# Start-up and phase-boundary overlap in the two-layer LoRA kernel: buffer placement, program order and waits

A Trainium2 kernel in raw Bass, reviewed for correctness before it was run.

## The reference

~~~python
import numpy as np
import jax
import jax.numpy as jnp
def _softmax(x, axis=-1):
    return jax.nn.softmax(x, axis=axis)
def _gelu(x):
    return jax.nn.gelu(x, approximate=True)
def _silu(x):
    return jax.nn.silu(x)
def _sigmoid(x):
    return jax.nn.sigmoid(x)
def _layernorm(x, axis=-1, eps=1e-05):
    m = jnp.mean(x, axis=axis, keepdims=True)
    v = jnp.var(x, axis=axis, keepdims=True)
    return (x - m) / jnp.sqrt(v + eps)
def _scatter_add(tgt, idx, src, axis=0):
    return tgt.at[idx].add(src)
def _segment_sum(src, seg, n):
    return jax.ops.segment_sum(src, seg, n)
kernel_name = 'mk_cond_resid_d2_seqx_r4_ffe75e'
def setup_inputs(seed: int=0):
    np.random.seed(seed)
    _w = jnp.asarray
    def _rec_inputs():
        import jax
        import jax.numpy as jnp
        _rk = jax.random.key(seed)
        x = -0.000125 + 0.9999 * jax.random.normal(jax.random.fold_in(_rk, 1), (8, 256, 1024), jnp.float32)
        _lenS = 256 - jax.random.randint(jax.random.fold_in(_rk, 7), (8,), 0, max(1, 256 // 4) + 1, jnp.int32)
        _lenS2 = 256 - jax.random.randint(jax.random.fold_in(_rk, 8), (8,), 0, max(1, 256 // 4) + 1, jnp.int32)
        itok_B_0_2 = jax.random.randint(jax.random.fold_in(_rk, 11), (8,), 0, 3, jnp.int32)
        itok_B_0_23 = jax.random.randint(jax.random.fold_in(_rk, 12), (8,), 0, 24, jnp.int32)
        return (x, itok_B_0_2, itok_B_0_23)
    x, itok_B_0_2, itok_B_0_23 = _rec_inputs()
    def _L0_cond_setup():
        import jax, jax.numpy as jnp
        import numpy as np
        B, S, D_IN, D_OUT = (4, 512, 1024, 1024)
        R, NUM_LABELERS = (32, 5)
        LORA_SCALING = 16 / 32
        key = jax.random.key(seed)
        k1, k2, k3, k4, k5 = jax.random.split(key, 5)
        x = jax.random.normal(k1, (B, S, D_IN), dtype=jnp.float32)
        labeler_index = jax.random.randint(k2, (B,), 0, NUM_LABELERS, dtype=jnp.int64)
        W = jax.random.normal(k3, (D_OUT, D_IN), dtype=jnp.float32) * 0.02
        lora_A = jax.random.normal(k4, (NUM_LABELERS, D_IN, R), dtype=jnp.float32) * 0.02
        lora_B_w = jax.random.normal(k5, (D_OUT, R), dtype=jnp.float32) * 0.02
        return {'x': x, 'labeler_index': labeler_index, 'W': W, 'lora_A': lora_A, 'lora_B_w': lora_B_w}
    _L0_cond_all = _L0_cond_setup()
    _L0_cond_in = {k: v for k, v in _L0_cond_all.items() if k in ('W', 'lora_A', 'lora_B_w')}
    del _L0_cond_all
    def _L1_cond_setup():
        import jax, jax.numpy as jnp
        import numpy as np
        R = 16
        ALPHA = 32
        SCALING = ALPHA / R
        SLOTS = 32
        IN_F = 1024
        OUT_F = 1024
        B, T = (8, 256)
        key = jax.random.key(seed)
        k1, k2, k3, k4, k5, k6 = jax.random.split(key, 6)
        x = jax.random.normal(k1, (B, T, IN_F), dtype=jnp.float32)
        adapter_mapping = jax.random.randint(k2, (B,), 0, SLOTS, dtype=jnp.int32)
        W = jax.random.normal(k3, (OUT_F, IN_F), dtype=jnp.float32) * 0.02
        b = jax.random.normal(k4, (OUT_F,), dtype=jnp.float32) * 0.02
        lora_As = jax.random.normal(k5, (SLOTS, IN_F, R), dtype=jnp.float32) * 0.02
        lora_Bs = jax.random.normal(k6, (SLOTS, R, OUT_F), dtype=jnp.float32) * 0.02
        return {'x': x, 'adapter_mapping': adapter_mapping, 'W': W, 'b': b, 'lora_As': lora_As, 'lora_Bs': lora_Bs}
    _L1_cond_all = _L1_cond_setup()
    _L1_cond_in = {k: v for k, v in _L1_cond_all.items() if k in ('W', 'b', 'lora_As', 'lora_Bs')}
    del _L1_cond_all
    return {'x': x, 'itok_B_0_2': itok_B_0_2, 'itok_B_0_23': itok_B_0_23, 'L0_cond_W': _L0_cond_in['W'], 'L0_cond_lora_A': _L0_cond_in['lora_A'], 'L0_cond_lora_B_w': _L0_cond_in['lora_B_w'], 'L1_cond_W': _L1_cond_in['W'], 'L1_cond_b': _L1_cond_in['b'], 'L1_cond_lora_As': _L1_cond_in['lora_As'], 'L1_cond_lora_Bs': _L1_cond_in['lora_Bs']}
def reference(x, itok_B_0_2, itok_B_0_23, L0_cond_W, L0_cond_lora_A, L0_cond_lora_B_w, L1_cond_W, L1_cond_b, L1_cond_lora_As, L1_cond_lora_Bs):
    import jax
    import jax.numpy as jnp
    def _L0_cond_ref(x, labeler_index, W, lora_A, lora_B_w):
        import jax, jax.numpy as jnp
        import numpy as np
        B, S, D_IN, D_OUT = (4, 512, 1024, 1024)
        R, NUM_LABELERS = (32, 5)
        LORA_SCALING = 16 / 32
        base = jnp.einsum('bsi,oi->bso', x, W)
        labelers_A = lora_A[labeler_index]
        low = jnp.einsum('bsi,bir->bsr', x, labelers_A)
        delta = jnp.einsum('bsr,or->bso', low, lora_B_w) * LORA_SCALING
        return base + delta
    def _L1_cond_ref(x, adapter_mapping, W, b, lora_As, lora_Bs):
        import jax, jax.numpy as jnp
        import numpy as np
        R = 16
        ALPHA = 32
        SCALING = ALPHA / R
        SLOTS = 32
        IN_F = 1024
        OUT_F = 1024
        B, T = (8, 256)
        base_out = jnp.einsum('bti,oi->bto', x, W) + b
        A = lora_As[adapter_mapping]
        Bm = lora_Bs[adapter_mapping]
        lora_h = jnp.einsum('bti,bir->btr', x, A)
        lora_out = jnp.einsum('btr,bro->bto', lora_h, Bm)
        return base_out + lora_out * SCALING
    x = x + _L0_cond_ref(x, itok_B_0_2, L0_cond_W, L0_cond_lora_A, L0_cond_lora_B_w)
    x = x + _L1_cond_ref(x, itok_B_0_23, L1_cond_W, L1_cond_b, L1_cond_lora_As, L1_cond_lora_Bs)
    return x
_drawn_inputs = setup_inputs
def setup_inputs(seed=0):
    import zlib
    import numpy as np
    out = dict(_drawn_inputs(seed))
    spreads = {}
    factors = {'L1_cond_b': 5.047}
    for name, (base, spread) in spreads.items():
        noise = np.random.default_rng([zlib.crc32(name.encode()), seed]).standard_normal(out[name].shape)
        drawn = base * np.exp(spread * noise) if base else spread * noise
        out[name] = jnp.asarray(drawn.astype(out[name].dtype))
    for name, factor in factors.items():
        out[name] = (out[name] * factor).astype(out[name].dtype)
    return out
~~~

## The kernel before

This version passed the check below.

~~~python
from contextlib import ExitStack
import concourse.bass as bass
from concourse import mybir
ACT = mybir.ActivationFunctionType
ALU = mybir.AluOpType
BF16 = mybir.dt.bfloat16
F32 = mybir.dt.float32
F32R = mybir.dt.float32r
I32 = mybir.dt.int32
B, T, D, RA, RB, NL, NS = 8, 256, 1024, 32, 16, 5, 32
S0, S1 = 0.5, 2.0
K = D // 128
NT = B * 2
U = RA + RB
CH = 280
MBW = 512 + 2 * U
RW = 2 * D + U
NWARM = 8
class Order:
    def __init__(self, names):
        self.names = list(names)
        self.at = {n: i + 1 for i, n in enumerate(self.names)}
        assert len(self.at) == len(self.names)
def split_pieces(m):
    return [(0, 256), (256, 512), (512, 1024)] if m == 0 else [(0, 1024)]
def early_loads():
    out = []
    for m in range(K):
        out.append(("C0", m, 0))
        for p in range(len(split_pieces(m))):
            out.append(("A", m, p))
        if m == 2:
            out.append(("B0", 0, 0))
        if m == 4:
            out.append(("A1", 0, 0))
        if m >= 4:
            out.append(("C1", 2 * (m - 4), 0))
            out.append(("C1", 2 * (m - 4) + 1, 0))
    out.append(("B1", 0, 0))
    return out
def lora_kernel(nc, xT, w0, w1T, la, lb, las, lbs, bias, i0, i1, out):
    LOADS = early_loads()
    pe_names = (
        [("P1", i) for i in range(K)] + [("GT", c) for c in range(3)] + [("BP", c) for c in range(2)]
        + [("TR", j) for j in range(2)] + [("TB", g, c) for g in range(2) for c in range(2)]
        + [("P2s", m) for m in range(K - 1)] + [("P2", i) for i in range(K)]
    )
    for t in range(NT):
        pe_names += [("U", t), ("UT", t), ("Z1", t), ("Z2", t)]
    pe_at = Order(pe_names).at
    act_prog, dve_prog = [], []
    for kind, m, p in LOADS:
        if kind == "A":
            lo, hi = split_pieces(m)[p]
            if lo <= 128 * m < hi:
                dve_prog.append(("I", kind, m))
        if (kind == "C0" and m < 4) or (kind == "C1" and m >= 4):
            dve_prog.append(("I", kind, m))
        act_prog.append(("H", kind, m, p))
        if kind == "B0":
            act_prog.append(("ZB",))
        dve_prog.append(("L", kind, m, p))
        if kind == "B0":
            dve_prog.append(("LB",))
    for i in range(K):
        act_prog.append(("MH", 0, i))
        dve_prog.append(("ML", 0, i))
    dve_prog += [("TM",)]
    act_prog += [("TMH",), ("GTS", 0), ("GTS", 1)]
    dve_prog += [("TML",), ("GTS", 2)]
    for c in range(2):
        act_prog.append(("BT", c))
        dve_prog.append(("BR", c))
    act_prog += [("BQ", 1), ("BQ", 2), ("BQ", 3)]
    for j in range(2):
        act_prog.append(("GH", j))
        dve_prog.append(("GL", j))
    for g in range(2):
        for c in range(2):
            dve_prog.append(("RG", g, c))
    for g in range(2):
        act_prog.append(("RH", g))
        dve_prog.append(("RL", g))
    act_prog.append(("bH",))
    dve_prog.append(("bL",))
    for h in range(2):
        act_prog.append(("xH", 0, h))
        dve_prog.append(("xL", 0, h))
    def slots(b):
        act_prog.extend([("aH", b), ("gH", b)])
        dve_prog.extend([("aL", b), ("gL", b)])
    slots(0)
    slots(1)
    for i in range(K):
        act_prog.append(("MH", 1, i))
        dve_prog.append(("ML", 1, i))
    for t in range(NT):
        b, h = divmod(t, 2)
        act_prog += [("UH", t), ("ST", t)]
        dve_prog += [("UL", t)]
        if b + 1 < B:
            act_prog.append(("xH", b + 1, h))
            dve_prog.append(("xL", b + 1, h))
            if h == 0 and b >= 1:
                slots(b + 1)
        dve_prog += [("zU", t), ("zO", t)]
        act_prog += [("zF", t)]
        if t == NT - 1:
            dve_prog.append(("zG", t))
    act_at, dve_at = Order(act_prog).at, Order(dve_prog).at
    P2BANK = [3, 4, 1, 2, 5, 6, 7, 0]
    SETS = [(3, 4, 1), (2, 5, 6)]
    TBANK = [7, 0]
    ctx = ExitStack()
    with ctx:
        sem = lambda n: ctx.enter_context(nc.semaphore(n))
        base = -(-nc.sbuf_base // 64) * 64
        arena = ctx.enter_context(nc.sbuf_tensor("arena", [128, (nc.sbuf_usable_end - base) // 4 - 16], F32))
        used = [0]
        def at(name, shape, dt, offset):
            return nc.alloc_sbuf_tensor_at(name, [128] + shape, dt, offset=base + offset)
        def region(size):
            o = used[0]
            used[0] += size
            return o
        ABLK, CBLK = 2144 * 4, 4096
        oA = region(K * ABLK)
        oC1 = region(K * CBLK)
        oCM = region(2 * K * MBW * 4)
        oMA = region(2 * K * 512 * 4)
        oRG = region(16384)
        oB1 = region(8192)
        oGHL = region(8192)
        oS = region(3072)
        oID = region(512)
        oMK = region(64)
        oUS = region(1024)
        assert base + used[0] <= nc.sbuf_usable_end
        A = at("A", [K, 2144], F32R, oA)
        C1 = at("C1", [K, 2, 512], F32R, oC1)
        C0 = at("C0", [K, 2, 512], F32R, oCM)
        MB = at("MB", [2, K, MBW], F32R, oCM)
        gts = at("gts", [D], F32, oCM + 32768)
        ZB = at("ZB", [K, 64], F32R, oCM + 32768 + 4096)
        Rg = at("Rg", [2, D], F32, oCM)
        Brep = at("Brep", [D], F32, oCM + 8192)
        Bt = at("Bt", [D], F32, oCM + 12288)
        braw = at("braw", [D], F32, oCM + 16384)
        bHL = at("bHL", [2, D], F32R, oCM + 20480)
        MA = at("MA", [2, K, 512], F32R, oMA)
        rawA = [at(f"rawA{i}", [D], F32, oMA + 4096 * i) for i in range(4)]
        rawC = [at(f"rawC{i}", [512], F32, oMA + 16384 + 2048 * i) for i in range(4)]
        rawB0 = at("rawB0", [K, RA], F32, oMA + 24576)
        rawA1 = at("rawA1", [B, K, RB], F32, oMA + 25600)
        RG = at("RG", [2, 2, D], F32R, oRG)
        A1 = at("A1", [2, K, B * RB], F32R, oRG)
        rawB1 = at("rawB1", [D], F32, oRG + 8192)
        B1 = at("B1", [2, D], F32R, oB1)
        G = at("G", [2, K, B * RB], F32R, oGHL)
        warm = at("warm", [512], BF16, oGHL)
        Tm = at("Tm", [B, RA], F32, oS)
        THL = at("THL", [2, B, RA], F32R, oS + 1024)
        rawA0 = [at(f"rawA0{i}", [K, RA], F32, oS + 1024 * i) for i in range(2)]
        ST = [at(f"ST{i}", [128], F32R, oS + 2048 + 512 * i) for i in range(2)]
        ident = at("ident", [128], F32, oID)
        mask = at("mask", [B], F32, oMK)
        US = [at(f"US{i}", [128], F32R, oUS + 512 * i) for i in range(2)]
        XHL = [at(f"XHL{i}", [2, K, T], F32R, oA + ABLK * 3 * i) for i in range(2)]
        xraw = [at(f"xraw{i}", [K, T], F32, oA + ABLK * (3 * i + 2)) for i in range(2)]
        zo = [at(f"zo{i}", [D], F32, oA + ABLK * 6 + 4096 * i) for i in range(4)]
        R = [at(f"R{i}", [RW], F32R, oC1 + CBLK * 3 * i) for i in range(2)]
        bank = [ctx.enter_context(nc.psum_tensor(f"bank{i}", [128, 512], F32)) for i in range(8)]
        s_pe, s_act, s_dve = sem("s_pe"), sem("s_act"), sem("s_dve")
        s_pool = sem("s_pool")
        d_A = [sem(f"d_A{i}") for i in range(4)]
        d_A0p = [sem(f"d_A0p{i}") for i in range(3)]
        d_C = [sem(f"d_C{i}") for i in range(4)]
        d_B0, d_A1, d_B1, d_bias = sem("d_lb"), sem("d_las"), sem("d_lbs"), sem("d_bias")
        d_x = [sem(f"d_x{i}") for i in range(2)]
        d_a0 = [sem(f"d_a0{i}") for i in range(2)]
        d_R = [sem(f"d_R{i}") for i in range(2)]
        d_z = [sem(f"d_z{i}") for i in range(4)]
        pool_at = Order(["warm", "id0", "ident", "mk0", "mk1", "mask", "zb", "us0", "us1", "R0", "R1"]).at
        c_index = {}
        for kind, m, _ in LOADS:
            if kind in ("C0", "C1"):
                c_index[kind, m] = len(c_index)
        c_order = sorted(c_index, key=c_index.get)
        def last_a(m):
            return len(split_pieces(m)) - 1
        R_DMAS = {b: (80 if b < 2 else 64) for b in range(B)}
        def r_ready(b):
            return sum(R_DMAS[c] for c in range(b % 2, b + 1, 2))
        block = ctx.enter_context(nc.Block())
        @block.gpsimd
        def _(eng):
            eng.memset(warm[:, :], 0.0).then_inc(s_pool, 1)
            eng.memset(ident[:, :], 0.0).then_inc(s_pool, 1)
            eng.wait_ge(s_pool, pool_at["id0"])
            eng.affine_select(out=ident[:, :], in_=ident[:, :], compare_op=ALU.not_equal, fill=1.0, base=0,
                              pattern=[[-1, 128]], channel_multiplier=1).then_inc(s_pool, 1)
            eng.memset(mask[:, :], S0).then_inc(s_pool, 1)
            eng.wait_ge(s_pool, pool_at["mk0"])
            eng.affine_select(out=mask[:, :], in_=mask[:, :], compare_op=ALU.is_ge, fill=0.0, base=0,
                              pattern=[[-RB, B]], channel_multiplier=1).then_inc(s_pool, 1)
            eng.wait_ge(s_pool, pool_at["mk1"])
            eng.affine_select(out=mask[:, :], in_=mask[:, :], compare_op=ALU.is_ge, fill=0.0, base=RB - 1,
                              pattern=[[RB, B]], channel_multiplier=-1).then_inc(s_pool, 1)
            eng.memset(ZB[:, :, 0:RA].bitcast(F32), 0.0).then_inc(s_pool, 1)
            for i in range(2):
                eng.memset(US[i][:, 0:U].bitcast(F32), 0.0)
                eng.memset(US[i][:, U:U + 1].bitcast(F32), 1.0)
                eng.memset(US[i][:, U + 1:128].bitcast(F32), 0.0).then_inc(s_pool, 1)
            for i in range(2):
                eng.wait_ge(s_pe, pe_at["P2s", 3 * i + 2])
                eng.memset(R[i][:, :].bitcast(F32), 0.0).then_inc(s_pool, 1)
        @block.sync
        def _(eng):
            def load(kind, m, p):
                if kind == "A":
                    lo, hi = split_pieces(m)[p]
                    if m >= 4:
                        eng.wait_ge(s_dve, dve_at["L", "A", m - 4, last_a(m - 4)])
                    s = d_A0p[p] if m == 0 else d_A[m % 4]
                    eng.dma_start(rawA[m % 4][:, lo:hi], w0[128 * m:128 * (m + 1), lo:hi]).then_inc(s, 16)
                elif kind in ("C0", "C1"):
                    n = c_index[kind, m]
                    if n >= 4:
                        k0, m0 = c_order[n - 4]
                        eng.wait_ge(s_dve, dve_at["L", k0, m0, 0])
                    o = 512 * (kind == "C1")
                    eng.dma_start(rawC[n % 4][:, :], w1T[128 * m:128 * (m + 1), o:o + 512]).then_inc(d_C[n % 4], 16)
                elif kind == "B0":
                    eng.dma_start(rawB0[:, :, :], lb).then_inc(d_B0, 16)
                elif kind == "A1":
                    for b in range(B):
                        eng.dma_start(rawA1[:, b, :, :], las[bass.ds(ia1[b], 1), :, :, :].rearrange(
                            "o p k r -> p (o k) r")).then_inc(d_A1, 16)
                elif kind == "B1":
                    for b in range(B):
                        eng.dma_start(rawB1[RB * b:RB * (b + 1), :], lbs[bass.ds(ia1[b], 1), :, :].rearrange(
                            "o r n -> (o r) n")).then_inc(d_B1, 16)
            ia0, ia1 = [], []
            for n, (kind, m, p) in enumerate(LOADS):
                if kind == "A1":
                    for b in range(B):
                        ia1.append(eng.value_load(i1[0:1, b:b + 1], min_val=0, max_val=NS - 1))
                load(kind, m, p)
            for b in range(B):
                ia0.append(eng.value_load(i0[0:1, b:b + 1], min_val=0, max_val=NL - 1))
            def load_a0(b):
                if b >= 2:
                    eng.wait_ge(s_dve, dve_at["aL", b - 2])
                eng.dma_start(rawA0[b % 2][:, :, :], la[bass.ds(ia0[b], 1), :, :, :].rearrange(
                    "o p k r -> p (o k) r")).then_inc(d_a0[b % 2], 16)
            def load_x(b):
                if b >= 2:
                    eng.wait_ge(s_dve, dve_at["xL", b - 2, 1])
                eng.dma_start(xraw[b % 2][:, :, :], xT[b]).then_inc(d_x[b % 2], 16)
            def load_r(b):
                g, q = divmod(b, 4)
                s = d_R[b % 2]
                def move(o, i):
                    eng.dma_start(o.bitcast(F32), i.bitcast(F32)).then_inc(s, 16)
                if b < 2:
                    eng.wait_ge(s_pool, pool_at[f"R{b}"])
                    move(R[b % 2][48:49, 0:2 * D], bHL[0:1, :, :].rearrange("p a n -> p (a n)"))
                else:
                    eng.wait_ge(s_pe, pe_at["Z2", 2 * (b - 2) + 1])
                u = RG[32 * q:32 * q + 32, g, :, :]
                v = B1[RB * b:RB * (b + 1), :, :]
                move(R[b % 2][0:32, 0:2 * D], u.rearrange("p a n -> p (a n)"))
                move(R[b % 2][64:96, 0:D], u[:, 0, :])
                move(R[b % 2][32:48, 0:2 * D], v.rearrange("p a n -> p (a n)"))
                move(R[b % 2][96:112, 0:D], v[:, 0, :])
            def store(t):
                if t < NT - 1:
                    eng.wait_ge(s_act, act_at["zF", t])
                    eng.wait_ge(s_dve, dve_at["zO", t])
                    eng.dma_start(out[128 * t:128 * (t + 1), :], zo[t % 4][:, :]).then_inc(d_z[t % 4], 16)
                else:
                    eng.wait_ge(s_dve, dve_at["zO", t])
                    eng.dma_start(out[128 * t:128 * (t + 1), 512:D], zo[t % 4][:, 512:D]).then_inc(d_z[t % 4], 16)
                    eng.wait_ge(s_act, act_at["zF", t])
                    eng.wait_ge(s_dve, dve_at["zG", t])
                    eng.dma_start(out[128 * t:128 * (t + 1), 0:512], zo[t % 4][:, 0:512]).then_inc(d_z[t % 4], 16)
            eng.wait_ge(s_pe, pe_at["BP", 1])
            eng.dma_start(braw[0:1, :], bias).then_inc(d_bias, 16)
            eng.wait_ge(s_pe, pe_at["TB", 1, 1])
            load_a0(0)
            load_a0(1)
            eng.wait_ge(s_pe, pe_at["P2s", 2])
            load_x(0)
            eng.wait_ge(s_act, act_at["bH",])
            eng.wait_ge(s_dve, dve_at["bL",])
            load_r(0)
            eng.wait_ge(s_pe, pe_at["P2s", 5])
            load_x(1)
            load_r(1)
            for t in range(NT):
                b, h = divmod(t, 2)
                if t >= 1:
                    store(t - 1)
                if h == 0 and b >= 1 and b + 1 < B:
                    load_r(b + 1)
                if h == 0 and b + 2 < B:
                    load_a0(b + 2)
                    load_x(b + 2)
            store(NT - 1)
            for i in range(4):
                eng.wait_ge(d_z[i], 16 * (NT // 4 + (i == (NT - 1) % 4)))
        def parts(kind, m, p):
            if kind == "A":
                lo, hi = split_pieces(m)[p]
                s, v = (d_A0p[p], 16) if m == 0 else (d_A[m % 4], 16 * (m // 4 + (m % 4 != 0)))
                return rawA[m % 4][:, lo:hi], A[:, m, lo:hi], A[:, m, 1088 + lo:1088 + hi], s, v
            if kind in ("C0", "C1"):
                n = c_index[kind, m]
                c = C0 if kind == "C0" else C1
                return rawC[n % 4][:, :], c[:, m, 0, :], c[:, m, 1, :], d_C[n % 4], 16 * (n // 4 + 1)
            if kind == "B0":
                return rawB0[:, :, :], A[:, :, D:D + RA], A[:, :, D + RA:D + 2 * RA], d_B0, 16
            if kind == "A1":
                h, l = (A1[:, x, :, :].rearrange("p k (b r) -> p b k r", b=B) for x in range(2))
                return rawA1[:, :, :, :], h, l, d_A1, 16 * B
            return rawB1[:, :], B1[:, 0, :], B1[:, 1, :], d_B1, 16 * B
        def slot(b, x):
            o = 0 if b % 2 == 0 else U + 512
            return MB[:, x, :, o:o + RA], MB[:, x, :, o + RA:o + U]
        def u_cols(t):
            o = 0 if (t // 2) % 2 == 0 else CH - U
            return slice(o, o + U)
        def z_cols(t):
            if (t // 2) % 2 == 0:
                return slice(U, CH), slice(512, 744), slice(744, D)
            return slice(0, CH - U), slice(792, D), slice(512, 792)
        @block.scalar
        def _(eng):
            def copy(o, i, scale=1.0):
                return eng.activation(o, i, ACT.Copy, scale=scale)
            for op in act_prog:
                k = op[0]
                if k == "H":
                    _, kind, m, p = op
                    raw, h, _, s, v = parts(kind, m, p)
                    eng.wait_ge(s, v)
                    if ("I", kind, m) in dve_at:
                        lo, hi = split_pieces(m)[p] if kind == "A" else (0, 512)
                        if kind != "A" or lo <= 128 * m < hi:
                            eng.wait_ge(s_dve, dve_at["I", kind, m])
                    ins = copy(h, raw, S1 if kind == "B1" else 1.0)
                elif k == "ZB":
                    eng.wait_ge(s_pool, pool_at["zb"])
                    ins = copy(ZB[:, :, RA:2 * RA], rawB0[:, :, :])
                elif k == "MH":
                    _, c, i = op
                    if c == 0:
                        eng.wait_ge(s_pe, pe_at["P1", i])
                        if i == 0:
                            eng.wait_ge(s_dve, dve_at["L", *LOADS[-1]])
                        ins = copy(MA[:, 0, i, :], bank[i][:, :])
                    else:
                        eng.wait_ge(s_pe, pe_at["P2", i])
                        ins = copy(MB[:, 0, i, U:U + 512], bank[P2BANK[i]][:, :])
                elif k == "TMH":
                    eng.wait_ge(s_dve, dve_at["TM",])
                    ins = copy(THL[:, 0, :, :], Tm[:, :, :])
                elif k == "GTS":
                    c = op[1]
                    eng.wait_ge(s_pe, pe_at["GT", c])
                    ins = copy(gts[:, 352 * c:352 * (c + 1)], bank[c][:, 0:352])
                elif k == "BT":
                    c = op[1]
                    eng.wait_ge(s_pe, pe_at["BP", 1])
                    ins = copy(Bt[0:32, 512 * c:512 * (c + 1)], bank[3 + c][32:64, :], S0)
                elif k == "BQ":
                    q = op[1]
                    eng.wait_ge(s_dve, dve_at["BR", 1])
                    ins = copy(Brep[32 * q:32 * q + 32, :], Brep[0:32, :])
                elif k == "GH":
                    j = op[1]
                    eng.wait_ge(s_pe, pe_at["TR", j])
                    ins = copy(G[:, 0, 4 * j:4 * j + 4, :].rearrange("p k n -> p (k n)"), bank[1 + j][:, :])
                elif k == "RH":
                    g = op[1]
                    eng.wait_ge(s_dve, dve_at["RG", g, 1])
                    ins = copy(RG[:, g, 0, :], Rg[:, g, :])
                elif k == "bH":
                    eng.wait_ge(d_bias, 16)
                    ins = copy(bHL[0:1, 0, :], braw[0:1, :])
                elif k == "xH":
                    _, b, h = op
                    if h == 0:
                        eng.wait_ge(d_x[b % 2], 16 * (b // 2 + 1))
                    if b >= 2:
                        eng.wait_ge(s_pe, pe_at["Z2", 2 * (b - 2) + h])
                    elif b == 1:
                        eng.wait_ge(s_pe, pe_at["P2s", 4])
                    ins = copy(XHL[b % 2][:, 0, :, 128 * h:128 * (h + 1)], xraw[b % 2][:, :, 128 * h:128 * (h + 1)])
                elif k == "aH":
                    b = op[1]
                    eng.wait_ge(d_a0[b % 2], 16 * (b // 2 + 1))
                    if b >= 2:
                        eng.wait_ge(s_pe, pe_at["U", 2 * (b - 2) + 1])
                    else:
                        eng.wait_ge(d_R[0], r_ready(0))
                        eng.wait_ge(d_R[1], r_ready(1))
                        eng.wait_ge(s_dve, dve_at["RL", 1])
                    ins = copy(slot(b, 0)[0], rawA0[b % 2][:, :, :])
                elif k == "gH":
                    b = op[1]
                    ins = copy(slot(b, 0)[1], G[:, 0, :, RB * b:RB * (b + 1)].bitcast(F32))
                elif k == "UH":
                    t = op[1]
                    eng.wait_ge(s_pe, pe_at["U", t])
                    if t >= 2:
                        eng.wait_ge(s_pe, pe_at["UT", t - 2])
                    elif t == 0:
                        eng.wait_ge(s_pool, pool_at["us1"])
                    ins = copy(US[t % 2][:, 0:U], bank[SETS[t % 2][0]][:, u_cols(t)])
                elif k == "ST":
                    t = op[1]
                    eng.wait_ge(s_pe, pe_at["UT", t])
                    if t >= 2:
                        eng.wait_ge(s_pe, pe_at["Z2", t - 2])
                    ins = copy(ST[t % 2][:, :], bank[TBANK[t % 2]][:, 0:128])
                elif k == "zF":
                    t = op[1]
                    eng.wait_ge(s_pe, pe_at["Z2", t])
                    if t >= 4:
                        eng.wait_ge(d_z[t % 4], 16 * (t // 4))
                    w = 256 if t == NT - 1 else 512
                    ins = copy(zo[t % 4][:, 0:w], bank[SETS[t % 2][2]][:, 0:w])
                ins.then_inc(s_act, 1)
        @block.vector
        def _(eng):
            def rest(o, i, h):
                return eng.tensor_tensor(o, i, h.bitcast(F32), ALU.subtract)
            eye = ident[:, :]
            for op in dve_prog:
                k = op[0]
                if k == "I":
                    _, kind, m = op
                    p = 0
                    if kind == "A":
                        p = [n for n, (lo, hi) in enumerate(split_pieces(m)) if lo <= 128 * m < hi][0]
                    raw, _, _, s, v = parts(kind, m, p)
                    o = (128 * m - (split_pieces(m)[p][0] if kind == "A" else 0)) % (D if kind == "A" else 512)
                    eng.wait_ge(s, v)
                    eng.wait_ge(s_pool, pool_at["ident"])
                    ins = eng.tensor_tensor(raw[:, o:o + 128], raw[:, o:o + 128], eye, ALU.add)
                elif k == "L":
                    _, kind, m, p = op
                    raw, h, l, s, v = parts(kind, m, p)
                    eng.wait_ge(s_act, act_at["H", kind, m, p])
                    if kind == "B1":
                        ins = eng.scalar_tensor_tensor(out=l, in0=raw, scalar=S1, in1=h.bitcast(F32),
                                                       op0=ALU.mult, op1=ALU.subtract)
                    else:
                        ins = rest(l, raw, h)
                elif k == "LB":
                    ins = rest(A[:, :, 1088 + D:1088 + D + RA], rawB0[:, :, :], A[:, :, D:D + RA])
                elif k == "ML":
                    _, c, i = op
                    eng.wait_ge(s_act, act_at["MH", c, i])
                    if c == 0:
                        ins = rest(MA[:, 1, i, :], bank[i][:, :], MA[:, 0, i, :])
                    else:
                        ins = rest(MB[:, 1, i, U:U + 512], bank[P2BANK[i]][:, :], MB[:, 0, i, U:U + 512])
                elif k == "TM":
                    eng.wait_ge(s_pe, pe_at["GT", 2])
                    eng.wait_ge(s_pool, pool_at["mask"])
                    ins = eng.tensor_tensor(Tm[:, :, :], bank[2][:, 320:352].unsqueeze(1).to_broadcast([128, B, RA]),
                                            mask[:, :].unsqueeze(2).to_broadcast([128, B, RA]), ALU.mult)
                elif k == "TML":
                    eng.wait_ge(s_act, act_at["TMH",])
                    ins = rest(THL[:, 1, :, :], Tm[:, :, :], THL[:, 0, :, :])
                elif k == "GTS":
                    ins = eng.tensor_copy(gts[:, 704:D], bank[2][:, 0:320])
                elif k == "BR":
                    c = op[1]
                    eng.wait_ge(s_act, act_at["BT", c])
                    ins = eng.scalar_tensor_tensor(out=Brep[0:32, 512 * c:512 * (c + 1)], in0=bank[3 + c][0:32, :],
                                                   scalar=S0, in1=Bt[0:32, 512 * c:512 * (c + 1)],
                                                   op0=ALU.mult, op1=ALU.add)
                elif k == "GL":
                    j = op[1]
                    eng.wait_ge(s_act, act_at["GH", j])
                    v = [G[:, x, 4 * j:4 * j + 4, :].rearrange("p k n -> p (k n)") for x in range(2)]
                    ins = rest(v[1], bank[1 + j][:, :], v[0])
                elif k == "RG":
                    _, g, c = op
                    eng.wait_ge(s_pe, pe_at["TB", g, c])
                    eng.wait_ge(s_act, act_at["BQ", 3])
                    ins = eng.tensor_tensor(Rg[:, g, 512 * c:512 * (c + 1)], bank[(5 + 2 * g + c) % 8][:, :],
                                            Brep[:, 512 * c:512 * (c + 1)], ALU.add)
                elif k == "RL":
                    g = op[1]
                    eng.wait_ge(s_act, act_at["RH", g])
                    ins = rest(RG[:, g, 1, :], Rg[:, g, :], RG[:, g, 0, :])
                elif k == "bL":
                    eng.wait_ge(s_act, act_at["bH",])
                    ins = rest(bHL[0:1, 1, :], braw[0:1, :], bHL[0:1, 0, :])
                elif k == "xL":
                    _, b, h = op
                    eng.wait_ge(s_act, act_at["xH", b, h])
                    c = slice(128 * h, 128 * (h + 1))
                    ins = rest(XHL[b % 2][:, 1, :, c], xraw[b % 2][:, :, c], XHL[b % 2][:, 0, :, c])
                elif k == "aL":
                    b = op[1]
                    eng.wait_ge(s_act, act_at["aH", b])
                    ins = rest(slot(b, 1)[0], rawA0[b % 2][:, :, :], slot(b, 0)[0])
                elif k == "gL":
                    b = op[1]
                    ins = eng.tensor_copy(slot(b, 1)[1], G[:, 1, :, RB * b:RB * (b + 1)].bitcast(F32))
                elif k == "UL":
                    t = op[1]
                    eng.wait_ge(s_act, act_at["UH", t])
                    ins = rest(US[t % 2][:, 64:64 + U], bank[SETS[t % 2][0]][:, u_cols(t)], US[t % 2][:, 0:U])
                elif k in ("zU", "zO"):
                    t = op[1]
                    eng.wait_ge(s_pe, pe_at["Z1", t])
                    if t >= 4:
                        eng.wait_ge(d_z[t % 4], 16 * (t // 4))
                    src, du, do = z_cols(t)
                    if k == "zU":
                        ins = eng.tensor_copy(zo[t % 4][:, du], bank[SETS[t % 2][0]][:, src])
                    else:
                        ins = eng.tensor_copy(zo[t % 4][:, do], bank[SETS[t % 2][1]][:, 0:CH])
                elif k == "zG":
                    t = op[1]
                    eng.wait_ge(s_act, act_at["zF", t])
                    ins = eng.tensor_copy(zo[t % 4][:, 256:512], bank[SETS[t % 2][2]][:, 256:512])
                ins.then_inc(s_dve, 1)
        @block.tensor
        def _(eng):
            mm = eng.matmul
            signals = []
            def done(ins, *name):
                signals.append(name)
                ins.then_inc(s_pe, 1)
            eng.wait_ge(s_pool, pool_at["warm"])
            for _ in range(NWARM):
                mm(bank[7][:, :], warm[:, 0:128], warm[:, :], start=True, stop=True)
            AH = lambda m, lo, hi: A[:, m, lo:hi]
            AL = lambda m, lo, hi: A[:, m, 1088 + lo:1088 + hi]
            for m in range(K):
                eng.wait_ge(s_act, act_at["H", "C0", m, 0])
                for i in range(K):
                    c = slice(128 * i, 128 * (i + 1))
                    p = [n for n, (lo, hi) in enumerate(split_pieces(m)) if lo <= 128 * i < hi][0]
                    first = 128 * i == split_pieces(m)[p][0]
                    if first:
                        eng.wait_ge(s_act, act_at["H", "A", m, p])
                    mm(bank[i][:, :], AH(m, c.start, c.stop), C0[:, m, 0, :], start=(m == 0), stop=False)
                    if i == 0:
                        eng.wait_ge(s_dve, dve_at["L", "C0", m, 0])
                    mm(bank[i][:, :], AH(m, c.start, c.stop), C0[:, m, 1, :], start=False, stop=False)
                    if first:
                        eng.wait_ge(s_dve, dve_at["L", "A", m, p])
                    ins = mm(bank[i][:, :], AL(m, c.start, c.stop), C0[:, m, 0, :], start=False, stop=(m == K - 1))
                    if m == K - 1:
                        done(ins, "P1", i)
            eng.wait_ge(s_act, act_at["H", "A1", 0, 0])
            eng.wait_ge(s_dve, dve_at["L", "A1", 0, 0])
            eng.wait_ge(s_dve, dve_at["LB",])
            for c in range(3):
                o = 352 * c
                eng.wait_ge(s_dve, dve_at["ML", 0, c])
                for n, (x, a) in enumerate(((0, AL), (1, AH), (0, AH))):
                    for m in range(K):
                        ins = mm(bank[c][:, 0:352], A1[:, x, m, :], a(m, o, o + 352),
                                 start=(n == 0 and m == 0), stop=(n == 2 and m == K - 1))
                done(ins, "GT", c)
            eng.wait_ge(s_act, act_at["ZB",])
            for c in range(2):
                C = (C0, C1)[c]
                eng.wait_ge(s_dve, dve_at["ML", 0, 3 + c])
                if c == 1:
                    eng.wait_ge(s_dve, dve_at["L", "C1", K - 1, 0])
                for m in range(K):
                    mm(bank[3 + c][0:64, :], A[:, m, D:D + 64], C[:, m, 0, :], start=(m == 0), stop=False)
                    ins = mm(bank[3 + c][0:64, :], ZB[:, m, :], C[:, m, 1, :], start=False, stop=(m == K - 1))
                done(ins, "BP", c)
            eng.wait_ge(s_act, act_at["GTS", 1])
            eng.wait_ge(s_dve, dve_at["GTS", 2])
            for j in range(2):
                for n in range(4):
                    i = 4 * j + n
                    ins = eng.transpose(bank[1 + j][:, 128 * n:128 * (n + 1)], gts[:, 128 * i:128 * (i + 1)], ident[:, :])
                done(ins, "TR", j)
            eng.wait_ge(s_dve, dve_at["TML",])
            eng.wait_ge(s_dve, dve_at["L", "B1", 0, 0])
            eng.wait_ge(s_dve, dve_at["ML", 0, K - 1])
            for g in range(2):
                for c in range(2):
                    bk = bank[(5 + 2 * g + c) % 8]
                    for n, (x, y) in enumerate(((0, 1), (1, 0), (0, 0))):
                        ins = mm(bk[:, :], THL[:, x, 4 * g:4 * g + 4, :].rearrange("p b r -> p (b r)"),
                                 B1[:, y, 512 * c:512 * (c + 1)], start=(n == 0), stop=(n == 2))
                    done(ins, "TB", g, c)
            free = {3: ("BR", 0), 4: ("BR", 1), 1: ("GL", 0), 2: ("GL", 1),
                    5: ("RG", 0, 0), 6: ("RG", 0, 1), 7: ("RG", 1, 0), 0: ("RG", 1, 1)}
            for m in range(K):
                for i in range(K):
                    bk = bank[P2BANK[i]]
                    if m == 0:
                        eng.wait_ge(s_dve, dve_at[free[P2BANK[i]]])
                    c = (128 * i, 128 * (i + 1))
                    mm(bk[:, :], AH(m, *c), C1[:, m, 0, :], start=(m == 0), stop=False)
                    mm(bk[:, :], AH(m, *c), C1[:, m, 1, :], start=False, stop=False)
                    ins = mm(bk[:, :], AL(m, *c), C1[:, m, 0, :], start=False, stop=(m == K - 1))
                    if m == K - 1:
                        done(ins, "P2", i)
                if m < K - 1:
                    done(ins, "P2s", m)
            for t in range(NT):
                b, h = divmod(t, 2)
                even = b % 2 == 0
                bU, bO, bF = (bank[n] for n in SETS[t % 2])
                x = lambda p, k: XHL[b % 2][:, p, k, 128 * h:128 * (h + 1)]
                r = R[b % 2]
                def passes(bk, M, o, w, order, lead=None, before=()):
                    for n, (px, pm) in enumerate(((1, 0), (0, 1), (0, 0))):
                        if n in dict(before):
                            dict(before)[n]()
                        for k in order:
                            if lead is not None:
                                lead(n, k)
                            ins = mm(bk[:, 0:w], x(px, k), M[:, pm, k, o:o + w],
                                     start=(n == 0 and k == order[0]), stop=False, skip_group_check=True)
                    return ins
                def delta(bk, o, w, stop=True):
                    mm(bk[:, 0:w], ST[t % 2][:, :], r[:, D + o:D + o + w], start=False, stop=False,
                       skip_group_check=True)
                    return mm(bk[:, 0:w], ST[t % 2][:, :], r[:, o:o + w], start=False, stop=True,
                              skip_group_check=True)
                def m_ready(n, k):
                    if t == 0 and n == 0:
                        eng.wait_ge(s_act, act_at["MH", 1, k])
                    if t == 0 and n == 1:
                        eng.wait_ge(s_dve, dve_at["ML", 1, k])
                eng.wait_ge(s_dve, dve_at["xL", b, h])
                if h == 0:
                    eng.wait_ge(s_dve, dve_at["gL", b])
                    eng.wait_ge(s_act, act_at["gH", b])
                if t >= 2:
                    eng.wait_ge(s_dve, dve_at["zU", t - 2])
                else:
                    eng.wait_ge(s_dve, dve_at["ML", 1, P2BANK.index(SETS[t][0])])
                ins = passes(bU, MB, 0 if even else MBW - CH, CH, range(K), lead=m_ready)
                done(ins, "U", t)
                if t >= 2:
                    eng.wait_ge(s_dve, dve_at["zO", t - 2])
                else:
                    eng.wait_ge(s_dve, dve_at["ML", 1, P2BANK.index(SETS[t][1])])
                def turn():
                    eng.wait_ge(s_dve, dve_at["UL", t])
                    if t >= 2:
                        eng.wait_ge(s_act, act_at["ST", t - 2])
                    else:
                        eng.wait_ge(s_dve, dve_at["ML", 1, P2BANK.index(TBANK[t])])
                    ins = eng.transpose(bank[TBANK[t % 2]][:, 0:128], US[t % 2][:, :].bitcast(F32), ident[:, :])
                    done(ins, "UT", t)
                passes(bO, MB, CH if even else U, CH, range(K), before=((2, turn),))
                if t >= 2:
                    eng.wait_ge(s_act, act_at["zF", t - 2])
                else:
                    eng.wait_ge(s_dve, dve_at["ML", 1, P2BANK.index(SETS[t][2])])
                def early():
                    eng.wait_ge(s_act, act_at["ST", t])
                    eng.wait_ge(d_R[b % 2], r_ready(b))
                    delta(bU, 464 if even else 792, CH)
                    done(delta(bO, 744 if even else 512, CH), "Z1", t)
                passes(bF, MA, 0, 512, [4, 5, 6, 7, 0, 1, 2, 3], before=((1, early),))
                done(delta(bF, 0, 512), "Z2", t)
            assert signals == [tuple(n) for n in pe_names]
_INS = ["xT", "w0", "w1T", "la", "lb", "las", "lbs", "bias", "i0", "i1"]
def kernel(**inputs):
    import numpy as np
    import concourse.bacc as bacc
    from concourse.bass_utils import run_bass_kernel_spmd
    g = {n: np.asarray(v) for n, v in inputs.items()}
    c = np.ascontiguousarray
    arrays = {
        "xT": c(g["x"].reshape(B, T, K, 128).transpose(0, 3, 2, 1)),
        "w0": c(g["L0_cond_W"]),
        "w1T": c(g["L1_cond_W"].T),
        "la": c(g["L0_cond_lora_A"].reshape(NL, K, 128, RA).transpose(0, 2, 1, 3)),
        "lb": c(g["L0_cond_lora_B_w"].reshape(K, 128, RA).transpose(1, 0, 2)),
        "las": c(g["L1_cond_lora_As"].reshape(NS, K, 128, RB).transpose(0, 2, 1, 3)),
        "lbs": c(g["L1_cond_lora_Bs"]),
        "bias": c(g["L1_cond_b"].reshape(1, D)),
        "i0": c(g["itok_B_0_2"].reshape(1, B)),
        "i1": c(g["itok_B_0_23"].reshape(1, B)),
    }
    nc = bacc.Bacc("TRN2", target_bir_lowering=False, num_devices=1)
    args = [nc.dram_tensor(n, arrays[n].shape, mybir.dt.from_np(arrays[n].dtype), kind="ExternalInput").ap()
            for n in _INS]
    out = nc.dram_tensor("out", (B * T, D), F32, kind="ExternalOutput").ap()
    lora_kernel(nc, *args, out)
    r = run_bass_kernel_spmd(nc, [arrays], core_ids=[0])
    return r.results[0]["out"].reshape(B, T, D)
~~~

## The change

The revision shortens the serial stretches around the second weight product. It loads the activation table early, moves the warm-up memset to VectorE, and adds the residual identity one load ahead. The `Brep` replication is split into two column halves, so the first half can start after `BP` 0. `R`, `xraw`, `XHL` and `zo` are placed again over the `A` and `C1` blocks in the order in which the second product releases them, so the `R` loads, slot fills and first `x` splits overlap that product.

~~~diff
--- before.py
+++ after.py
@@ -47,16 +47,17 @@
     )
     for t in range(NT):
         pe_names += [("U", t), ("UT", t), ("Z1", t), ("Z2", t)]
     pe_at = Order(pe_names).at
-    act_prog, dve_prog = [], []
-    for kind, m, p in LOADS:
+    def identity(kind, m, p):
         if kind == "A":
             lo, hi = split_pieces(m)[p]
-            if lo <= 128 * m < hi:
-                dve_prog.append(("I", kind, m))
-        if (kind == "C0" and m < 4) or (kind == "C1" and m >= 4):
-            dve_prog.append(("I", kind, m))
+            return [("I", kind, m)] if lo <= 128 * m < hi else []
+        return [("I", kind, m)] if (kind, m < 4) in (("C0", True), ("C1", False)) else []
+    act_prog, dve_prog = [("TAB",)], [("WM",)] + identity(*LOADS[0])
+    for n, (kind, m, p) in enumerate(LOADS):
+        if n + 1 < len(LOADS):
+            dve_prog += identity(*LOADS[n + 1])
         act_prog.append(("H", kind, m, p))
         if kind == "B0":
             act_prog.append(("ZB",))
         dve_prog.append(("L", kind, m, p))
@@ -70,9 +71,9 @@
     dve_prog += [("TML",), ("GTS", 2)]
     for c in range(2):
         act_prog.append(("BT", c))
         dve_prog.append(("BR", c))
-    act_prog += [("BQ", 1), ("BQ", 2), ("BQ", 3)]
+        act_prog += [("BQ", c, q) for q in (1, 2, 3)]
     for j in range(2):
         act_prog.append(("GH", j))
         dve_prog.append(("GL", j))
     for g in range(2):
@@ -82,16 +83,16 @@
         act_prog.append(("RH", g))
         dve_prog.append(("RL", g))
     act_prog.append(("bH",))
     dve_prog.append(("bL",))
-    for h in range(2):
-        act_prog.append(("xH", 0, h))
-        dve_prog.append(("xL", 0, h))
     def slots(b):
         act_prog.extend([("aH", b), ("gH", b)])
         dve_prog.extend([("aL", b), ("gL", b)])
     slots(0)
     slots(1)
+    for h in range(2):
+        act_prog.append(("xH", 0, h))
+        dve_prog.append(("xL", 0, h))
     for i in range(K):
         act_prog.append(("MH", 1, i))
         dve_prog.append(("ML", 1, i))
     for t in range(NT):
@@ -157,19 +158,20 @@
         rawB1 = at("rawB1", [D], F32, oRG + 8192)
         B1 = at("B1", [2, D], F32R, oB1)
         G = at("G", [2, K, B * RB], F32R, oGHL)
         warm = at("warm", [512], BF16, oGHL)
+        scrap = at("scrap", [16], F32, oGHL + 1024)
         Tm = at("Tm", [B, RA], F32, oS)
         THL = at("THL", [2, B, RA], F32R, oS + 1024)
         rawA0 = [at(f"rawA0{i}", [K, RA], F32, oS + 1024 * i) for i in range(2)]
         ST = [at(f"ST{i}", [128], F32R, oS + 2048 + 512 * i) for i in range(2)]
         ident = at("ident", [128], F32, oID)
         mask = at("mask", [B], F32, oMK)
         US = [at(f"US{i}", [128], F32R, oUS + 512 * i) for i in range(2)]
-        XHL = [at(f"XHL{i}", [2, K, T], F32R, oA + ABLK * 3 * i) for i in range(2)]
-        xraw = [at(f"xraw{i}", [K, T], F32, oA + ABLK * (3 * i + 2)) for i in range(2)]
-        zo = [at(f"zo{i}", [D], F32, oA + ABLK * 6 + 4096 * i) for i in range(4)]
-        R = [at(f"R{i}", [RW], F32R, oC1 + CBLK * 3 * i) for i in range(2)]
+        R = [at(f"R{i}", [RW], F32R, oA + ABLK * i) for i in range(2)]
+        xraw = [at(f"xraw{i}", [K, T], F32, oA + ABLK * (2 + i)) for i in range(2)]
+        XHL = [at(f"XHL{i}", [2, K, T], F32R, oC1 + CBLK * 4 * i) for i in range(2)]
+        zo = [at(f"zo{i}", [D], F32, oA + ABLK * (4 + i)) for i in range(4)]
         bank = [ctx.enter_context(nc.psum_tensor(f"bank{i}", [128, 512], F32)) for i in range(8)]
         s_pe, s_act, s_dve = sem("s_pe"), sem("s_act"), sem("s_dve")
         s_pool = sem("s_pool")
         d_A = [sem(f"d_A{i}") for i in range(4)]
@@ -179,9 +181,9 @@
         d_x = [sem(f"d_x{i}") for i in range(2)]
         d_a0 = [sem(f"d_a0{i}") for i in range(2)]
         d_R = [sem(f"d_R{i}") for i in range(2)]
         d_z = [sem(f"d_z{i}") for i in range(4)]
-        pool_at = Order(["warm", "id0", "ident", "mk0", "mk1", "mask", "zb", "us0", "us1", "R0", "R1"]).at
+        pool_at = Order(["id0", "ident", "mk0", "mk1", "mask", "zb", "us0", "us1", "R0", "R1"]).at
         c_index = {}
         for kind, m, _ in LOADS:
             if kind in ("C0", "C1"):
                 c_index[kind, m] = len(c_index)
@@ -193,9 +195,8 @@
             return sum(R_DMAS[c] for c in range(b % 2, b + 1, 2))
         block = ctx.enter_context(nc.Block())
         @block.gpsimd
         def _(eng):
-            eng.memset(warm[:, :], 0.0).then_inc(s_pool, 1)
             eng.memset(ident[:, :], 0.0).then_inc(s_pool, 1)
             eng.wait_ge(s_pool, pool_at["id0"])
             eng.affine_select(out=ident[:, :], in_=ident[:, :], compare_op=ALU.not_equal, fill=1.0, base=0,
                               pattern=[[-1, 128]], channel_multiplier=1).then_inc(s_pool, 1)
@@ -211,9 +212,9 @@
                 eng.memset(US[i][:, 0:U].bitcast(F32), 0.0)
                 eng.memset(US[i][:, U:U + 1].bitcast(F32), 1.0)
                 eng.memset(US[i][:, U + 1:128].bitcast(F32), 0.0).then_inc(s_pool, 1)
             for i in range(2):
-                eng.wait_ge(s_pe, pe_at["P2s", 3 * i + 2])
+                eng.wait_ge(s_pe, pe_at["P2s", i])
                 eng.memset(R[i][:, :].bitcast(F32), 0.0).then_inc(s_pool, 1)
         @block.sync
         def _(eng):
             def load(kind, m, p):
@@ -288,16 +289,16 @@
             eng.dma_start(braw[0:1, :], bias).then_inc(d_bias, 16)
             eng.wait_ge(s_pe, pe_at["TB", 1, 1])
             load_a0(0)
             load_a0(1)
-            eng.wait_ge(s_pe, pe_at["P2s", 2])
-            load_x(0)
             eng.wait_ge(s_act, act_at["bH",])
             eng.wait_ge(s_dve, dve_at["bL",])
             load_r(0)
-            eng.wait_ge(s_pe, pe_at["P2s", 5])
+            load_r(1)
+            eng.wait_ge(s_pe, pe_at["P2s", 2])
+            load_x(0)
+            eng.wait_ge(s_pe, pe_at["P2s", 3])
             load_x(1)
-            load_r(1)
             for t in range(NT):
                 b, h = divmod(t, 2)
                 if t >= 1:
                     store(t - 1)
@@ -339,9 +340,12 @@
             def copy(o, i, scale=1.0):
                 return eng.activation(o, i, ACT.Copy, scale=scale)
             for op in act_prog:
                 k = op[0]
-                if k == "H":
+                if k == "TAB":
+                    eng.wait_ge(s_dve, dve_at["WM",])
+                    ins = copy(scrap[:, 8:16], scrap[:, 0:8])
+                elif k == "H":
                     _, kind, m, p = op
                     raw, h, _, s, v = parts(kind, m, p)
                     eng.wait_ge(s, v)
                     if ("I", kind, m) in dve_at:
@@ -370,14 +374,15 @@
                     eng.wait_ge(s_pe, pe_at["GT", c])
                     ins = copy(gts[:, 352 * c:352 * (c + 1)], bank[c][:, 0:352])
                 elif k == "BT":
                     c = op[1]
-                    eng.wait_ge(s_pe, pe_at["BP", 1])
+                    eng.wait_ge(s_pe, pe_at["BP", c])
                     ins = copy(Bt[0:32, 512 * c:512 * (c + 1)], bank[3 + c][32:64, :], S0)
                 elif k == "BQ":
-                    q = op[1]
-                    eng.wait_ge(s_dve, dve_at["BR", 1])
-                    ins = copy(Brep[32 * q:32 * q + 32, :], Brep[0:32, :])
+                    _, c, q = op
+                    n = slice(512 * c, 512 * (c + 1))
+                    eng.wait_ge(s_dve, dve_at["BR", c])
+                    ins = copy(Brep[32 * q:32 * q + 32, n], Brep[0:32, n])
                 elif k == "GH":
                     j = op[1]
                     eng.wait_ge(s_pe, pe_at["TR", j])
                     ins = copy(G[:, 0, 4 * j:4 * j + 4, :].rearrange("p k n -> p (k n)"), bank[1 + j][:, :])
@@ -393,10 +398,12 @@
                     if h == 0:
                         eng.wait_ge(d_x[b % 2], 16 * (b // 2 + 1))
                     if b >= 2:
                         eng.wait_ge(s_pe, pe_at["Z2", 2 * (b - 2) + h])
-                    elif b == 1:
-                        eng.wait_ge(s_pe, pe_at["P2s", 4])
+                    elif b == 0:
+                        eng.wait_ge(s_pe, pe_at["P2s", 3])
+                    else:
+                        eng.wait_ge(s_pe, pe_at["P2", K - 1])
                     ins = copy(XHL[b % 2][:, 0, :, 128 * h:128 * (h + 1)], xraw[b % 2][:, :, 128 * h:128 * (h + 1)])
                 elif k == "aH":
                     b = op[1]
                     eng.wait_ge(d_a0[b % 2], 16 * (b // 2 + 1))
@@ -438,9 +445,12 @@
                 return eng.tensor_tensor(o, i, h.bitcast(F32), ALU.subtract)
             eye = ident[:, :]
             for op in dve_prog:
                 k = op[0]
-                if k == "I":
+                if k == "WM":
+                    eng.memset(scrap[:, :], 0.0)
+                    ins = eng.memset(warm[:, :], 0.0)
+                elif k == "I":
                     _, kind, m = op
                     p = 0
                     if kind == "A":
                         p = [n for n, (lo, hi) in enumerate(split_pieces(m)) if lo <= 128 * m < hi][0]
@@ -490,9 +500,9 @@
                     ins = rest(v[1], bank[1 + j][:, :], v[0])
                 elif k == "RG":
                     _, g, c = op
                     eng.wait_ge(s_pe, pe_at["TB", g, c])
-                    eng.wait_ge(s_act, act_at["BQ", 3])
+                    eng.wait_ge(s_act, act_at["BQ", c, 3])
                     ins = eng.tensor_tensor(Rg[:, g, 512 * c:512 * (c + 1)], bank[(5 + 2 * g + c) % 8][:, :],
                                             Brep[:, 512 * c:512 * (c + 1)], ALU.add)
                 elif k == "RL":
                     g = op[1]
@@ -538,9 +548,9 @@
             signals = []
             def done(ins, *name):
                 signals.append(name)
                 ins.then_inc(s_pe, 1)
-            eng.wait_ge(s_pool, pool_at["warm"])
+            eng.wait_ge(s_dve, dve_at["WM",])
             for _ in range(NWARM):
                 mm(bank[7][:, :], warm[:, 0:128], warm[:, :], start=True, stop=True)
             AH = lambda m, lo, hi: A[:, m, lo:hi]
             AL = lambda m, lo, hi: A[:, m, 1088 + lo:1088 + hi]
~~~

## The check

The check is the build for the chip, then a run in the instruction-level simulator with its race detector on. The run must end, and the outputs must be finite and agree with the reference within bounds. The ways it can end:

A. it passes
B. a data race: two accesses to the same memory (SBUF, PSUM or DRAM) that nothing orders, a PSUM bank conflict among them
C. a semaphore race: a wait that different increments can meet, or an increment or clear that is not ordered with a wait and can change what the wait sees
D. deadlock or hang: instructions wait on each other for ever, whether the build finds the cycle, the simulator stops, or the run times out
E. NaN or inf turns up in an output or on the way
F. wrong values: finite, but they differ from the reference by more than the check allows
G. a read of memory that was never written or still holds another tile's data, or an access out of bounds
H. the build refuses the kernel: no space, an operand or instruction that the hardware rules do not allow, or a check of the builder such as low-precision accumulation
I. the chip stops the program with an error

## The review, before the run

**Placement over `A` and `C1` (highest risk).** An `A` block is 2144·4 = 8576 bytes.
- `R[i]` needs 2096·4 = 8384 bytes in block i. Pool clears it after `wait_ge(s_pe, pe_at["P2s", i])`. Every later matmul reads `A[:, m]` with m > i only, so the block is dead.
- `xraw[i]` needs 8192 bytes in block 2+i. `load_x(0)` waits `P2s` 2 and `load_x(1)` waits `P2s` 3, which match.
- `zo[i]` sits in blocks 4 to 7 and is first written after `Z1` 0, when all of P2 is over.
- `XHL[i]` is 2·8·256·4 = 16384 bytes, exactly four `C1` blocks. `XHL[0]` covers m = 0..3, and `xH` waits `P2s` 3. `XHL[1]` covers m = 4..7, and `xH` waits `("P2", K - 1)`.
- VectorE's `xL` waits for `xH`, so it inherits both orders. The old ACT and DVE writers of `A` and `C1` were awaited by PE before P2, so they are ordered through `s_pe`.

**`BT` now waits `("BP", c)`.** `Bt` (oCM+12288) and `Brep` (oCM+8192) lie over `C0[:, 3]` and `C0[:, 2]`. BP 0 is the last reader of `C0`, because `C = (C0, C1)[c]` makes BP 1 read `C1`, `A` and `ZB`. `ZB` starts at oCM+36864, beyond the 32768 bytes of `C0`. In PSUM, BT 0 and BR 0 read bank 3 while BP 1 writes bank 4.

**`BQ` in halves.** ACT runs BT 0, three BQ, BT 1, three BQ. DVE runs BR 0, then BR 1. BR 1 needs BT 1, which needs only BP 1 and earlier ACT work, so there is no cycle. `RG` (g, c) waits `("BQ", c, 3)`, which follows `BR` c, so all four partition groups of that half are written. BQ 1 writes columns 512 to 1023 only, disjoint from what RG (0, 0) reads.

**Identity one load ahead.** DVE now waits for DMA n+1 before `L` of load n. That load's issue may depend on `L` of a reused buffer. The nearest reuse is four `C` loads back (for example `C1` 3 on `C1` 0), at least four entries earlier in `LOADS`, so its `L` comes before the new wait. Each `I` is emitted once; `Order` asserts uniqueness. `H` still waits `I`, and `L` waits `H`.

**Slots before `xH(0, h)`.** `aH`, with the `aL` and `gL` that follow it, overwrites parts of `Rg`, `Brep`, `braw` and `bHL`. It still waits `d_R[0]` ≥ 80, `d_R[1]` ≥ 80 and `RL` 1. Of the second product, both `R` loads now need only `P2s` 0 and 1, through Pool, and are issued before the waits for `load_x`. P2 itself needs only `BR`, `GL` and `RG`, all earlier in DVE order. No cycle exists.

**Warm-up and table load.** `warm` is 1024 bytes at oGHL and `scrap` starts at oGHL+1024, so they do not overlap. Only the second memset increments `s_dve`, and ACT reads `scrap` after it. The increment comes from the later instruction on the in-order DVE queue; the Trainium skill's PSUM page describes VectorE's queue as strict FIFO. The earlier version used the same form on Pool for `US`. `GH` overwrites both buffers only after PE's `TR`.

**Counts.**
- Pool now makes ten increments for ten names: id0 = 1, ident = 2, mk0 = 3, mk1 = 4, mask = 5, zb = 6, us0 = 7, us1 = 8, R0 = 9, R1 = 10.
- `TAB`, `WM` and the six `BQ` entries each increment once, and every wait is looked up by name.
- `d_R`, `d_x` and `d_a0` totals are unchanged. `load_r(2)` still waits `Z2` 1, after all readers of the first total.

**Uninitialised reads.** `R` is cleared across all 128 partitions before the partial-row DMAs. `scrap[:, 0:8]` is written before `TAB` reads it.

**Numerics.** The arithmetic is the same. The replication is only cut by columns and the identity is still added before the high/low split.

**Least trusted place.** The early `BT` write over `C0` deserves the least trust, with the `XHL[0]` release at `P2s` 3 next. Both close on the lines quoted.

Chances: A 92%, B 3%, C 1%, D 1%, E 0.5%, F 1%, G 0.5%, H 0.7%, I 0.3%.

Forecast: A

## The result

The version passed the check.

## Which parts matter

Each of these was run through the same check:

- the change without its part at lines 215 to 299 (from `eng.wait_ge(s_pe, pe_at["P2s", 3 * i + 2])`) of the kernel before: passed the check

## Why

The new placement holds because each buffer now sits in blocks that the second product has already finished with, and each first write waits for that release.

**`R`, `xraw`, `zo` over `A`.** One block is 2144·4 = 8576 bytes.
- `R[i]` (8384 bytes) fits in block i. Pool clears it after `eng.wait_ge(s_pe, pe_at["P2s", i])`.
- `xraw[i]` (8192 bytes) fits in block 2+i. Sync waits `P2s` 2 before `load_x(0)` and `P2s` 3 before `load_x(1)`.
- `zo[i]` lies in blocks 4 to 7 and is first written after `Z1` 0, past the whole product.

Had `R[1]` been placed in block 2 with the same wait, Pool's memset would have run against the trip m = 2 that reads that block.

**`XHL` over `C1`.** Each `XHL` is 16384 bytes, which is four `C1` blocks. The new branch for `b == 0` waits `P2s` 3, and this line is needed. Without it `xH` for batch 0 would be ordered only through `load_x(0)`, which follows `P2s` 2. ACT's `xH` writes `C1` blocks 0 and 1, but VectorE's `xL`, which is ordered through `xH`, writes blocks 2 and 3, and PE could still be reading block 3. For `b == 1` the wait on `("P2", K - 1)` is implied already: those `xH` entries follow `UH` 0 in `act_prog`, and `U` 0 follows the product on PE.

**`BQ` in halves.** ACT now runs `BT` 0, three `BQ`, `BT` 1, three `BQ`. Each `BQ` waits `dve_at["BR", c]`. Had it kept `dve_at["BR", 1]`, ACT would stop at its first `BQ`. On DVE, `BR` 1 waits for `BT` 1, which stands after that `BQ` in ACT's order: a deadlock. `RG` (g, c) waits `act_at["BQ", c, 3]`, so its column half is filled in all four partition groups.

**`BT` after `BP` c.** `Bt` and `Brep` cover `C0` blocks 3 and 2. `BP` 0 is the last reader of `C0`, since `C = (C0, C1)[c]` gives `BP` 1 the other tensor. `BT` 0 and `BR` 0 read bank 3 while `BP` 1 writes bank 4.

**Identity one load ahead.** On DVE, `I` of load n+1 stands before `L` of load n. The DMA of a later load may wait for `L` of the buffer's previous user. The closest such pairs in `LOADS` are five entries apart (`C1` 0 and `C1` 3, for example), so a lead of one closes no cycle. A lead of five or more could.

**Slots before batch 0's `x`.** The slot fills overwrite, among others, parts of `Rg`, `Brep`, `Bt`, `braw` and `bHL`; the bytes in `bHL` are written by `aL` and `gL`, which follow `aH`. `aH` waits for both `R` totals of 80 and for `RL` 1. The loads read `RG`, `B1` and `bHL`, and `load_r(0)` follows `bH` and `bL`, so nothing in flight still reads the overwritten bytes.

**What the runs decide.** The full change passed. So did the change without the part at lines 215 to 299, where Pool waits `3 * i + 2` and Sync keeps the old order. None of those waits is earlier than the new layout needs, and P2 needs nothing from the slots, so the delay closes no cycle. The part is therefore not needed for correctness. The slips described above were not run, and no other part was left out on its own. No timing is shown, so any gain in speed is open.

## On a chip

The pass does not show that the chip's float32r products keep the accuracy of the high/low split; nothing shown settles that. The two memsets of `WM` share one increment on the second; the code shows that a `TAB` that read `scrap` before its memset landed would do no harm, since nothing reads what `TAB` writes.

## The review in hindsight

The review forecast A and was right. The step that decided it was matching each moved buffer, in bytes, to the `A` or `C1` blocks it covers and then to the trip of the second product that last reads them, with `XHL[0]` tied to `P2s` 3. It also traced the two interleaved programs for `BQ` and found no cycle.

Two points could have been sharper. It listed the `XHL` waits side by side without noting that the one for `b == 0` is indispensable, while the one for `b == 1` is already implied by ACT's program order. For the identity lead it said "at least four entries"; counting `LOADS` gives five. Neither changes the verdict.

## What to carry to other kernels

When buffers are moved over memory that a running product still reads, work out in bytes which blocks each one covers, and check the first write to each block, by every engine or DMA that writes there, against the trip that last reads that block. When one engine's program is split and interleaved, check that each wait names the matching half, because a wait on the last half can point behind the waiter itself. When work is pulled ahead of a buffer's release, count the lead against the shortest reuse distance in the load order.
